# Layer-normalised causal quadratic attention plus a top-two mixture of experts

A Trainium2 kernel in raw Bass, and a series of changes to it. Each change is traced through the code, then its result is given.

The kernel runs 16 batches as a software pipeline: one iteration scores batch `i`, runs the experts of batch `i - 1` and projects batch `i + 1`, in 20 slots (`SLOTS`). TensorE does the matmuls and transposes and passes the three PSUM banks `ps_x` from one use to the next. ScalarE squares the scores and evacuates banks, GpSimd applies the causal mask, and VectorE splits operands, routes tokens and multiplies tiles. Batch 0's iteration also normalises and transposes the remaining pairs of batches and computes the routing logits, at slots set by constants such as `PAIR_SLOT` and `LOGIT_SLOT`. Crossings between engines are ordered by semaphores, most of whose awaited counts are computed from the batch, tile or slot number.

## The inputs

The reference program's inputs, by name, type and shape:

~~~text
L0_attn_hidden_states: float32 [16, 512, 128]
L0_attn_Wq: float32 [128, 256]
L0_attn_Wk: float32 [128, 256]
L0_attn_Wv: float32 [128, 128]
L0_attn_Wo: float32 [128, 128]
L0_ffn_gate_w: float32 [8, 128]
L0_ffn_lb_bias: float32 [8]
L0_ffn_expert_gate_w: float32 [8, 64, 128]
L0_ffn_expert_up_w: float32 [8, 64, 128]
L0_ffn_expert_down_w: float32 [8, 128, 64]
L0_ffn_shared_gate_w: float32 [128, 128]
L0_ffn_shared_up_w: float32 [128, 128]
L0_ffn_shared_down_w: float32 [128, 128]
~~~

## The kernel

This version passes the check below. Parts that the changes do not touch are left out, as marked.

~~~python
import concourse.bass as bass
from concourse import mybir
from contextlib import ExitStack
NB, S, D = 16, 512, 128
H, F, DV = 16, 16, 8
E, I = 8, 64
P = 128
NC = S // P
NT = NB * NC
GROUP = 4
NG = H // GROUP
UNITS = GROUP + 1
SLOTS = NG * UNITS
OCT = 8
NOCT = H // OCT
TILES = E * I // P + 1
HID = TILES * P
PARTS = 3
Q_SLOTS = (0, 1, 2, 0, 1, 0)
K_SLOTS = (0, 0, 0, 1, 1, 2)
KROWS = F * len(Q_SLOTS)
VW = 32
LN_EPS, TOP_EPS, ATT_EPS = 1e-5, 1e-8, 1e-9
MASKS = 2 * GROUP + 1
PAIRS, QUADS, HALVES = NB // 2, NB // 4, 2
X_GROUPS = ((0, 1), (1, 4), (4, PAIRS))
PAIR_SLOT = (None, 3, 4, 5, 9, 10, 11, 12)
LOGIT_SLOT = (4, 6, 11, 13)
V_SLOT, PROJECT_SLOTS = 1, (7, 8, 14, 15)
ROOT_SLOT = 8
SEL_SLOT = 1
SIGMOID_SLOT = (9, 15)
POOL_CHUNKS = (1, 1, 1)
WQ, WK, WV = 0, H * F, 2 * H * F
GATE = WV + H * DV
UP = GATE + HID
WCOLS = UP + HID
def moe_attention_program(nc, x, w_in, w_v, w_o, w_down, w_route, route_bias, out):
    fp32, bf16, fp32r, i32 = mybir.dt.float32, mybir.dt.bfloat16, mybir.dt.float32r, mybir.dt.int32
    ALU, ACT, AX = mybir.AluOpType, mybir.ActivationFunctionType, mybir.AxisListType
    ctx = ExitStack()
    with ctx:
        def sb(name, shape, dt=fp32):
            return ctx.enter_context(nc.sbuf_tensor(name, shape, dt))
        def sem(name):
            return ctx.enter_context(nc.semaphore(name))
        def scratch(name, shape, dt=fp32):
            return nc.dram_tensor(name, shape, dt, kind="Internal").ap()
# ... lines 49 to 87 left out
        ps_s = ctx.enter_context(nc.psum_tensor("ps_s", [P, 2, 1024], fp32))
        ps_av = ctx.enter_context(nc.psum_tensor("ps_av", [P, S], fp32))
        ps_x = [ctx.enter_context(nc.psum_tensor(f"ps_x{n}", [P, S], fp32)) for n in range(3)]
        (B_VT, B_G0, B_U0, B_G1, B_V, B_U1, B_G2, B_U2, B_G3, B_U3, B_G4, B_U4,
         B_Q0, B_K0, B_Q1, B_K1, B_OUT) = (ps_x[n % 3] for n in range(1, 18))
        B_G, B_U, B_P = (B_G0, B_G1, B_G2, B_G3, B_G4), (B_U0, B_U1, B_U2, B_U3, B_U4), (B_Q0, B_K0, B_Q1, B_K1)
# ... lines 94 to 126 left out
        STACK_DMAS = 2 * len(Q_SLOTS)
        xres_in, sums_out, num_in, den_in, recip_out, rec_in, y_out = (sem(n) for n in (
            "xres_in", "sums_out", "num_in", "den_in", "recip_out", "rec_in", "y_out"))
        block = ctx.enter_context(nc.Block())
        def batch_cols(b):
            return bass.ds(b * S, S) if not isinstance(b, int) else slice(b * S, b * S + S)
        def tile_bank(b, t):
# ... lines 134 to 136 left out
        def group_of(k):
            return next(g for g, (k0, k1) in enumerate(X_GROUPS) if k0 <= k < k1)
# ... lines 139 to 141 left out
        def rows_of(t, b):
            return t[bass.ds(b, 1)].rearrange("a (c p) d -> p (a c) d", p=P)
        @block.sync
        def _(sp):
            for g, (k0, k1) in enumerate(X_GROUPS):
                sp.dma_start(xnT[:, 2 * k0 * S:2 * k1 * S].rearrange("p (k d) -> p k d", d=D),
                             x[2 * k0:2 * k1].rearrange("b (c p) d -> p (b c) d", p=P)).then_inc(x_in[g], 16)
                if g == 0:
                    sp.dma_start(w_raw[:, 0:GATE], w_in[:, 0:GATE]).then_inc(wp_in, 16)
            for dst, src in ((wr_s[:, 0:E], w_route), (bias_s[:], route_bias.partition_broadcast(P)),
                             (w_raw[:, GATE:WCOLS], w_in[:, GATE:WCOLS]), (wv_s[:], w_v), (wo_s[:], w_o),
                             (wd_s[:], w_down)):
                sp.dma_start(dst, src).then_inc(w_in_sem, 16)
            def stacks(b, o):
                if not isinstance(b, int) or b > 0:
                    sp.wait_ge(scores_ready, (b - 1) * SLOTS + 2 * UNITS * (o + 1))
                    sp.sem_inc(turns, 1)
                for n, (stack, slots) in enumerate(((q_st, Q_SLOTS), (k_st, K_SLOTS))):
                    tile = 2 * o + n
                    for part, ready in enumerate((part0_ready, part1_ready, part2_ready)):
                        sp.wait_ge(ready, b * 4 + tile + 1)
                        sp.sem_inc(turns, 1)
                        for r in range(len(slots)):
                            if slots[r] == part:
                                sp.dma_start(stack[r * F:(r + 1) * F, o], qk_parts[:, tile, part]).then_inc(stack_in[o], 16)
            def load_chosen(b):
                for half in range(2):
                    src = sel_d[bass.ds(b, 1)].rearrange("a (j t) s -> t a j s", t=2)[half]
                    sp.dma_start(chosen[half * I:(half + 1) * I],
                                 src.to_broadcast([I, TILES - 1, S])).then_inc(chosen_in, 16)
            def iteration(i, attend, experts, project):
                f, n = i - 1, i + 1
                if attend:
                    stacks(i, 1)
                if experts:
                    if not isinstance(f, int) or f > 0:
                        sp.wait_ge(y_ready, f)
                        sp.sem_inc(turns, 1)
                    sp.dma_start(xres[:], rows_of(x, f)).then_inc(xres_in, 16)
                    if isinstance(i, int) and i == 1:
                        sp.wait_ge(selT_ready, 1)
                        sp.dma_start(sel_d.rearrange("(q b) e (c p) -> (b e c) q p", b=4, p=P), selT[:]).then_inc(sel_out, 16)
                        sp.wait_ge(sel_out, 16)
                        load_chosen(0)
                    sp.wait_ge(raw_ready, f * NG + NG)
                    for j in range(GROUP):
                        sp.dma_start(sums_d[:, j * NG:(j + 1) * NG, :],
                                     raw[32 * j:32 * j + DV + 1]).then_inc(sums_out, 16)
                    sp.wait_ge(sums_out, f * (16 * GROUP) + 16 * GROUP)
                    sp.dma_start(den[:], sums_d[DV].rearrange("h (k s) -> (h k) s", s=S // OCT)).then_inc(den_in, 16)
                    if not isinstance(f, int) or f > 0:
                        sp.wait_ge(num_sum, f)
                    sp.dma_start(num[:], sums_d[0:DV].rearrange("d h s -> h d s")).then_inc(num_in, 16)
                    sp.wait_ge(recip_ready, f + 1)
                    sp.dma_start(recip_d.rearrange("h (k s) -> (h k) s", s=S // OCT), denr[:]).then_inc(recip_out, 16)
                    sp.wait_ge(recip_out, f * 16 + 16)
                    if not isinstance(f, int) or f > 0:
                        sp.wait_ge(att_ready, f)
                    sp.dma_start(rec[:], recip_d.unsqueeze(1).to_broadcast([H, DV, S])).then_inc(rec_in, 16)
                if attend and experts:
                    sp.wait_ge(hid_masked, f * (TILES - 1) + TILES - 1)
                    sp.sem_inc(turns, 1)
                    load_chosen(i)
                if project:
                    stacks(n, 0)
                if experts:
                    sp.wait_ge(y_ready, f + 1)
                    sp.sem_inc(turns, 1)
                    sp.dma_start(rows_of(out, f), y[:]).then_inc(y_out, 16)
# ... lines 211 to 219 left out
        def _(pool):
            steps = {}
            def step(ins, s):
                steps[s.name] = steps.get(s.name, 0) + 1
                ins.then_inc(s, 1)
                pool.wait_ge(s, steps[s.name])
            nc.gpsimd.memset(wr_s[:, E:VW], 0.0).then_inc(const_step, 1)
            nc.gpsimd.memset(ident[:], 0.0).then_inc(const_step, 1)
            nc.gpsimd.memset(vp[:], 0.0).then_inc(const_step, 1)
            nc.gpsimd.memset(ones[:], 1.0).then_inc(const_step, 1)
            pool.wait_ge(const_step, 4)
            nc.gpsimd.affine_select(out=ident[:], in_=ident[:], compare_op=ALU.not_equal, fill=1.0, base=0,
                                    pattern=[[-1, P]], channel_multiplier=1).then_inc(consts, 1)
            nc.gpsimd.memset(vp[:, :, :, DV:DV + 1], 1.0).then_inc(consts, 1)
            nc.gpsimd.iota(order[:], pattern=[[-1, E]], base=E, channel_multiplier=0,
                           allow_small_or_imprecise_dtypes=True).then_inc(consts, 1)
            nc.gpsimd.iota(count_i[:], pattern=[[1, S // OCT]], base=0, channel_multiplier=S // OCT).then_inc(consts, 1)
            def mask(b, u):
                g, j = divmod(u, UNITS)
                w = wts[:, g % 2, j, :]
                pool.wait_ge(squares_ready, b * SLOTS + u + 1)
                pool.sem_inc(turns, 1)
                keep = dict(compare_op=ALU.is_ge, fill=0.0, base=0, channel_multiplier=-1)
                if j < GROUP:
                    v = w.rearrange("p (a n) -> p a n", a=2)[:, :, 0:P]
                    nc.gpsimd.affine_select(out=v, in_=v, pattern=[[0, 2], [1, P]], **keep).then_inc(masked, 1)
                    v = w[:, 1024 - P:1024]
                    nc.gpsimd.affine_select(out=v, in_=v, pattern=[[1, P]], **keep).then_inc(masked, 1)
                else:
                    v = w.rearrange("p (a n) -> p a n", a=GROUP)[:, :, 0:P]
                    nc.gpsimd.affine_select(out=v, in_=v, pattern=[[0, GROUP], [1, P]], **keep).then_inc(masked, 1)
            def normalise(k):
                pool.wait_ge(rstd_ready, group_of(k) + 1)
                if k >= 2:
                    pool.wait_ge(xt_ready, 2 * (k - 1))
                for b in (2 * k, 2 * k + 1):
                    for c in range(NC - POOL_CHUNKS[group_of(k)], NC):
                        row = b * NC + c
                        to = xn[b % 4][:, c, :]
                        step(nc.gpsimd.tensor_tensor(to, xnT[:, row * D:row * D + D],
                                                     mean[:, row:row + 1].to_broadcast([P, D]), ALU.subtract), xn_pool_step)
                        nc.gpsimd.tensor_tensor(to, to, rstd[:, row:row + 1].to_broadcast([P, D]),
                                                ALU.mult).then_inc(xn_pool, 1)
            normalise(0)
            pool.wait_ge(w_in_sem, 16 * 6)
            cols = slice(GATE, WCOLS)
            nc.gpsimd.tensor_copy(w_hi[:, cols], w_raw[:, cols]).then_inc(w_split_hi, 1)
            pool.wait_ge(w_split_hi, 1)
            nc.gpsimd.tensor_tensor(w_lo[:, cols], w_raw[:, cols], w_hi[:, cols].bitcast(fp32),
                                    ALU.subtract).then_inc(w_split, 1)
            def iteration(i):
                for u in range(SLOTS):
                    mask(i, u)
            for u in range(SLOTS):
                mask(0, u)
                for k in range(1, PAIRS):
                    if PAIR_SLOT[k] == u + 2:
                        normalise(k)
            with pool.Fori(1, NB) as i:
                iteration(i)
        @block.scalar
        def _(act):
            def root(g):
                rows = slice(2 * NC * X_GROUPS[g][0], 2 * NC * X_GROUPS[g][1])
                act.wait_ge(var_ready, g + 1)
                nc.scalar.activation(tmp[:, rows], var[:, rows], ACT.Sqrt).then_inc(sqrt_ready, 1)
            def transposed(k):
                for b in (2 * k, 2 * k + 1):
                    act.wait_ge(xt_ready, b + 1)
                    nc.scalar.activation(xnT[:, batch_cols(b)], ps_x[b % 2][:], ACT.Copy).then_inc(xnT_ready, 1)
            def quad_out(q):
                act.wait_ge(quad_ps, q + 1)
                nc.scalar.activation(quad_logits, ps_x[2][:], ACT.Copy).then_inc(quad_ready, 1)
            def logits_out(q):
                act.wait_ge(logits_ps, q + 1)
                nc.scalar.activation(
                    logit[:, 4 * q * NC:4 * (q + 1) * NC, :].rearrange("p (b c) e -> p c b e", c=NC),
                    ps_x[2][:].rearrange("p (c b w) -> p c b w", b=4, w=VW)[:, :, :, 0:E], ACT.Copy).then_inc(logits_ready, 1)
            def sigmoids(h):
                rows = slice(h * NT // HALVES, (h + 1) * NT // HALVES)
                act.wait_ge(biased, h + 1)
                nc.scalar.activation(score[:, rows, :], logit[:, rows, :], ACT.Sigmoid).then_inc(scores_e, 1)
            def square(b, u):
                g, j = divmod(u, UNITS)
                act.wait_ge(scores_ready, b * SLOTS + u + 1)
                if j == 0 and not (isinstance(b, int) and b == 0 and g < 2):
                    act.wait_ge(av_ready, b * NG + g - 1)
                nc.scalar.activation(wts[:, g % 2, j, :], ps_s[:, u % 2, :], ACT.Square, bias=1.0,
                                     scale=0.25).then_inc(squares_ready, 1)
            def sums_out_of_psum(b, g):
                act.wait_ge(av_ready, b * NG + g + 1)
                if g == 0 and not (isinstance(b, int) and b == 0):
                    act.wait_ge(sums_out, b * (16 * GROUP))
                nc.scalar.activation(raw[:, g, :], ps_av[:], ACT.Copy).then_inc(raw_ready, 1)
            def silu(b, j):
                act.wait_ge(gate_ps, b * TILES + j + 1)
                if j >= 2:
                    act.wait_ge(hid_ready, b * TILES + j - 1)
                elif not (isinstance(b, int) and b == 0):
                    act.wait_ge(hid_ready, b * TILES)
                elif j == 0:
                    act.wait_ge(table_ready, 1)
                nc.scalar.activation(sil[:, j % 2, :], B_G[j][:], ACT.Silu).then_inc(silu_ready, 1)
            def part0(b, t):
                act.wait_ge(qk_ps, b * 4 + t + 1)
                if not (isinstance(b, int) and b == 0):
                    act.wait_ge(stack_in[t // 2], b * (16 * STACK_DMAS))
                nc.scalar.activation(qk_parts[:, t, 0, :], tile_bank(b, t), ACT.Copy).then_inc(part0_ready, 1)
            def v_out(b):
                act.wait_ge(v_ps, b + 1)
                if not (isinstance(b, int) and b == 0):
                    act.wait_ge(av_ready, b * NG)
                else:
                    act.wait_ge(consts, 4)
                nc.scalar.activation(vp[:].rearrange("p c h w -> p (c h) w")[:, :, 0:DV],
                                     B_V[:].rearrange("p (k d) -> p k d", d=DV), ACT.Copy).then_inc(vp_ready, 1)
            def iteration(i, attend, experts, project):
                f, n = i - 1, i + 1
                first, final = (isinstance(i, int) and i == k for k in (0, NB))
                if final:
                    sums_out_of_psum(f, NG - 1)
                project_slots = PROJECT_SLOTS if first else (11, 12, 13, 14)
                for u in range(SLOTS):
                    if attend:
                        square(i, u)
                    if first:
                        for q, slot in enumerate(LOGIT_SLOT):
                            if u == slot:
                                quad_out(q)
                            if u == slot + 1:
                                logits_out(q)
                        if u in PAIR_SLOT:
                            transposed(PAIR_SLOT.index(u))
                        if u in SIGMOID_SLOT:
                            sigmoids(SIGMOID_SLOT.index(u))
                    if u == SEL_SLOT and isinstance(i, int) and i == 1:
                        act.wait_ge(selT_ps, 1)
                        nc.scalar.activation(selT[:].rearrange("p q n -> p (q n)"), ps_x[0][:],
                                             ACT.Copy).then_inc(selT_ready, 1)
                    if experts and u in (1, 3, 5, 7, 9):
                        silu(f, (u - 1) // 2)
                    if u == 4 and experts and not final:
                        sums_out_of_psum(f, NG - 1)
                    if u == (V_SLOT if first else 4) and attend:
                        v_out(i)
                    if first and u == ROOT_SLOT:
                        root(2)
                    if attend and u in (9, 14, 19):
                        if first and u == 9:
                            act.wait_ge(w_split, 1)
                        sums_out_of_psum(i, u // UNITS - 1)
                    if project and u in project_slots:
                        part0(n, project_slots.index(u))
# ... lines 373 to 377 left out
            iteration(0, True, False, True)
            act.wait_ge(logits_ps, QUADS)
            nc.scalar.activation(sil[:, 0, 0:1], ones[:, 0:1], ACT.Silu).then_inc(table_ready, 1)
            iteration(1, True, True, True)
            with act.Fori(2, NB - 1) as i:
# ... lines 383 to 386 left out
        def _(dve):
            steps = {}
            def step(ins, s):
                steps[s.name] = steps.get(s.name, 0) + 1
                ins.then_inc(s, 1)
                dve.wait_ge(s, steps[s.name])
            def split_weights(cols, hi_sem, lo_sem):
                nc.vector.tensor_copy(w_hi[:, cols], w_raw[:, cols]).then_inc(hi_sem, 1)
                dve.wait_ge(hi_sem, 1)
                nc.vector.tensor_tensor(w_lo[:, cols], w_raw[:, cols], w_hi[:, cols].bitcast(fp32),
                                        ALU.subtract).then_inc(lo_sem, 1)
            def statistics(k):
                for c in range(k * 2 * NC, (k + 1) * 2 * NC):
                    nc.vector.bn_stats(stat[:, c, :], xnT[:, c * D:(c + 1) * D]).then_inc(stats_step, 1)
# ... lines 401 to 419 left out
            def normalise(k):
                if k >= 2:
                    dve.wait_ge(xt_ready, 2 * (k - 1))
                for b in (2 * k, 2 * k + 1):
                    for c in range(NC - POOL_CHUNKS[group_of(k)]):
                        row = b * NC + c
                        nc.vector.tensor_scalar(xn[b % 4][:, c, :], xnT[:, row * D:row * D + D], mean[:, row:row + 1],
                                                rstd[:, row:row + 1], ALU.subtract, ALU.mult).then_inc(xn_ready, 1)
            def split_x(b, hi, lo, hi_sem, lo_sem):
                nc.vector.tensor_scalar(hi[:], xnT[:, batch_cols(b)], 1.0, None, ALU.mult).then_inc(hi_sem, 1)
                dve.wait_ge(hi_sem, b + 1)
                nc.vector.tensor_tensor(lo[:], xnT[:, batch_cols(b)], hi[:].bitcast(fp32),
                                        ALU.subtract).then_inc(lo_sem, 1)
            def split_tile(b, t):
                r = rest[:, t % 2, :]
                dve.wait_ge(part0_ready, b * 4 + t + 1)
                if t >= 2:
                    dve.wait_ge(part2_ready, b * 4 + t - 1)
                elif not (isinstance(b, int) and b == 0):
                    dve.wait_ge(part2_ready, b * 4 + t - 1)
                nc.vector.tensor_tensor(r, tile_bank(b, t), qk_parts[:, t, 0, :], ALU.subtract).then_inc(rest_ready, 1)
                dve.wait_ge(rest_ready, b * 4 + t + 1)
                nc.vector.tensor_copy(qk_parts[:, t, 1, :], r).then_inc(part1_ready, 1)
                dve.wait_ge(part1_ready, b * 4 + t + 1)
                nc.vector.tensor_tensor(qk_parts[:, t, 2, :], r, qk_parts[:, t, 1, :],
                                        ALU.subtract).then_inc(part2_ready, 1)
            def hidden(b, j):
                dve.wait_ge(up_ps, b * TILES + j + 1)
                dve.wait_ge(silu_ready, b * TILES + j + 1)
                if j == 0 and not (isinstance(b, int) and b == 0):
                    dve.wait_ge(out_ps, b)
                nc.vector.tensor_tensor(hid[:, j, :], B_U[j][:], sil[:, j % 2, :], ALU.mult).then_inc(hid_ready, 1)
            def mask_hidden(b, j):
                if j == 0:
                    dve.wait_ge(chosen_in, b * 32 + 32)
                dve.wait_ge(hid_ready, b * TILES + j + 1)
                nc.vector.tensor_tensor(hid[:, j, :], hid[:, j, :], chosen[:, j, :], ALU.mult).then_inc(hid_masked, 1)
            def copy_xv(b):
                if not isinstance(b, int) or b > 0:
                    dve.wait_ge(v_ps, b)
                nc.vector.tensor_scalar(xv[:], xnT[:, batch_cols(b)], 1.0, None, ALU.mult).then_inc(xv_ready, 1)
            def add_route_bias(h):
                dve.wait_ge(logits_ready, (h + 1) * QUADS // HALVES)
                rows = slice(h * NT // HALVES, (h + 1) * NT // HALVES)
                nc.vector.tensor_tensor(logit[:, rows, :], logit[:, rows, :],
                                        bias_s[:].unsqueeze(1).to_broadcast([P, NT // HALVES, E]),
                                        ALU.add).then_inc(biased, 1)
            def routing(h):
                dve.wait_ge(scores_e, h + 1)
                dve.wait_ge(consts, 4)
                rows = slice(h * NT // HALVES, (h + 1) * NT // HALVES)
                wide = [P, NT // HALVES, E]
                o = order[:].unsqueeze(1).to_broadcast(wide)
                sc, first_one, second_one, r = (t[:, rows, :] for t in (score, one1, one2, rt))
                best1, best2, top = (t[:, rows] for t in (m1, m2, t1))
                def b3(t):
                    return t.unsqueeze(2).to_broadcast(wide)
                def best(m, one):
                    step(nc.vector.tensor_reduce(m, sc, AX.X, ALU.max), route_step)
                    step(nc.vector.tensor_tensor(r, sc, b3(m), ALU.is_equal), route_step)
                    step(nc.vector.tensor_tensor(r, r, o, ALU.mult), route_step)
                    step(nc.vector.tensor_reduce(top, r, AX.X, ALU.max), route_step)
                    step(nc.vector.tensor_tensor(one, r, b3(top), ALU.is_equal), route_step)
                best(best1, first_one)
                step(nc.vector.scalar_tensor_tensor(sc, first_one, -4.0, sc, ALU.mult, ALU.add), route_step)
                best(best2, second_one)
                step(nc.vector.tensor_tensor(r, first_one, second_one, ALU.add), route_step)
                nc.vector.tensor_scalar(
                    sel[:, h * NB // HALVES:(h + 1) * NB // HALVES].rearrange("p b e c -> p b c e"),
                    r.rearrange("p (b c) e -> p b c e", c=NC), 1.0, None, ALU.mult).then_inc(sel_ready, 1)
            def route_weights(h):
                rows = slice(h * NT // HALVES, (h + 1) * NT // HALVES)
                first_one, second_one, r = (t[:, rows, :] for t in (one1, one2, rt))
                best1, best2, total = (t[:, rows] for t in (m1, m2, sw))
                def b3(t):
                    return t.unsqueeze(2).to_broadcast([P, NT // HALVES, E])
# ... lines 496 to 505 left out
            def mean_weights():
                dve.wait_ge(wmean_ps, 1)
                nc.vector.tensor_copy(wmean[:], B_Q1[:, 0:2 * E].rearrange("p (a e) -> p a e", a=2)).then_inc(wmean_copied, 1)
                dve.wait_ge(wmean_copied, 1)
                step(nc.vector.tensor_scalar(wmean[:, 1, :], wmean[:, 1, :], 1.0, None, ALU.max), route_step)
                step(nc.vector.reciprocal(wmean[:, 1, :], wmean[:, 1, :]), route_step)
                step(nc.vector.tensor_tensor(wmean[:, 0, :], wmean[:, 0, :], wmean[:, 1, :], ALU.mult), route_step)
            def weigh_down():
                dve.wait_ge(w_in_sem, 16 * 6)
                for e in range(E):
                    r = slice(I * (e % 2), I * (e % 2) + I)
                    nc.vector.tensor_scalar(wd_s[r, e // 2, :], wd_s[r, e // 2, :], wmean[r, 0, e:e + 1], None,
                                            ALU.mult).then_inc(wd_ready, 1)
            def token_counts():
                dve.wait_ge(consts, 4)
                step(nc.vector.tensor_single_scalar(count_i[:], count_i[:], S - 1, ALU.bitwise_and), route_step)
                step(nc.vector.tensor_copy(count[:], count_i[:]), route_step)
                step(nc.vector.tensor_scalar(count[:], count[:], 1.0, None, ALU.add), route_step)
            def prepare_group(g):
                dve.wait_ge(x_in[g], 16)
                for k in range(*X_GROUPS[g]):
                    statistics(k)
                if g == 2:
                    add_route_bias(0)
                mean_and_rstd(g)
                for k in range(*X_GROUPS[g]):
                    normalise(k)
                    if g == 2 and k - X_GROUPS[2][0] < 2:
                        split_tile(1, k - X_GROUPS[2][0])
            def iteration(i, attend, experts, project):
                f, n = i - 1, i + 1
                second = isinstance(i, int) and i == 1
                if project:
                    dve.wait_ge(qk_ps, n * 4)
                    split_x(n, xb_hi, xb_lo, xb_hi_ready, xb_ready)
                if experts:
                    dve.wait_ge(vt_ps, f + 1)
                    nc.vector.tensor_tensor_scan(cum[:], ones[:], B_VT[:], 0.0, ALU.mult, ALU.add).then_inc(cum_ready, 1)
                    for j in range(TILES - 1):
                        if second and j < HALVES:
                            route_weights(j)
                        hidden(f, j)
                        if j > 0:
                            mask_hidden(f, j - 1)
                    dve.wait_ge(den_in, f * 16 + 16)
                    if not isinstance(f, int) or f > 0:
                        dve.wait_ge(recip_out, f * 16)
                    nc.vector.scalar_tensor_tensor(den[:], den[:], 2 * ATT_EPS, count[:], ALU.add,
                                                   ALU.add).then_inc(den_sum, 1)
                    dve.wait_ge(den_sum, f + 1)
                    nc.vector.reciprocal(denr[:], den[:]).then_inc(recip_ready, 1)
                    hidden(f, TILES - 1)
                    mask_hidden(f, TILES - 2)
                if attend:
                    if experts:
                        dve.wait_ge(up_ps, f * TILES + TILES)
                    split_x(i, xa_hi, xa_lo, xa_hi_ready, xa_ready)
                if not experts:
                    prepare_group(2)
                    routing(0)
                    add_route_bias(1)
                    split_tile(1, 2)
                    split_tile(1, 3)
                    routing(1)
                if project and experts:
                    split_tile(n, 0)
                    if second:
                        mean_weights()
                    if second:
                        weigh_down()
                    split_tile(n, 1)
                if experts:
                    dve.wait_ge(num_in, f * 16 + 16)
                    dve.wait_ge(cum_ready, f + 1)
                    nc.vector.tensor_tensor(cum[:], num[:], cum[:], ALU.add).then_inc(num_sum, 1)
                    dve.wait_ge(num_sum, f + 1)
                    dve.wait_ge(rec_in, f * 16 + 16)
                    if not isinstance(f, int) or f > 0:
                        dve.wait_ge(out_ps, f)
                    nc.vector.tensor_tensor(att[:], cum[:], rec[:], ALU.mult).then_inc(att_ready, 1)
                if project:
                    if experts:
                        split_tile(n, 2)
                        split_tile(n, 3)
                    copy_xv(n)
                if experts:
                    dve.wait_ge(out_ps, f + 1)
                    dve.wait_ge(xres_in, f * 16 + 16)
                    if not isinstance(f, int) or f > 0:
                        dve.wait_ge(y_out, f * 16)
                    nc.vector.tensor_tensor(y[:], B_OUT[:].rearrange("p (c d) -> p c d", d=D), xres[:],
                                            ALU.add).then_inc(y_ready, 1)
            dve.wait_ge(x_in[0], 16)
# ... lines 599 to 602 left out
            split_weights(slice(0, GATE), wp_hi, wp_split)
            dve.wait_ge(xnT_ready, 1)
            split_x(0, xb_hi, xb_lo, xb_hi_ready, xb_ready)
            copy_xv(0)
# ... lines 607 to 617 left out
        def _(pe):
            pe.wait_ge(consts, 4)
            def transpose_pair(k):
                if k >= 1:
                    pe.wait_ge(xnT_ready, 2 * k)
                for b in (2 * k, 2 * k + 1):
                    pe.wait_ge(xn_ready, normalised(b, False))
                    pe.wait_ge(xn_pool, normalised(b, True))
                    for c in range(NC):
                        last = nc.tensor.transpose(ps_x[b % 2][:, c * P:(c + 1) * P], xn[b % 4][:, c, :], ident[:])
                    last.then_inc(xt_ready, 1)
            def routing_logits(q):
                pe.wait_ge(xnT_ready, 4 * q + 4)
                if q == 0:
                    pe.wait_ge(w_in_sem, 16 * 6)
                else:
                    pe.wait_ge(logits_ready, q)
                for j in range(4):
                    last = nc.tensor.matmul(ps_x[2][32 * j:32 * j + VW, :], wr_s[:], xnT[:, batch_cols(4 * q + j)],
                                            start=True, stop=True)
                last.then_inc(quad_ps, 1)
            def transpose_logits(q):
                pe.wait_ge(quad_ready, q + 1)
                for c in range(NC):
                    last = nc.tensor.transpose(ps_x[2][:, c * P:(c + 1) * P], quad_logits[:, c * P:(c + 1) * P], ident[:])
                last.then_inc(logits_ps, 1)
            def three(bank, col, hi, lo, stop=True):
                nc.tensor.matmul(bank, w_hi[:, col:col + P], hi[:], start=True, stop=False)
                nc.tensor.matmul(bank, w_lo[:, col:col + P], hi[:], start=False, stop=False)
                return nc.tensor.matmul(bank, w_hi[:, col:col + P], lo[:], start=False, stop=stop)
            def project_tile(b, t):
                o, n = divmod(t, 2)
                col = (WQ, WK)[n] + o * P
                three(tile_bank(b, t), col, xb_hi, xb_lo).then_inc(qk_ps, 1)
            def scores(b, u):
                g, j = divmod(u, UNITS)
# ... lines 654 to 656 left out
                if u % (2 * UNITS) == 0:
                    pe.wait_ge(stack_in[o], b * (16 * STACK_DMAS) + 16 * STACK_DMAS)
                def chunk(head, key, dst):
                    h = head % OCT
# ... lines 661 to 667 left out
                else:
                    for jj in range(GROUP):
                        last = chunk(g * GROUP + jj, 2, ps[:, jj * 256:(jj + 1) * 256])
                last.then_inc(scores_ready, 1)
            AV = ((0, 0, 512), (1, 512, 896), (3, 896, 1024), (2, None, None))
            def weighted(b, g, n):
                key, lo, hi = AV[n]
                if n == 0:
                    pe.wait_ge(masked, b * (NG * MASKS) + (g + 1) * MASKS)
                    if not (isinstance(b, int) and b == 0 and g == 0):
                        pe.wait_ge(raw_ready, b * NG + g)
                    if g == 0:
                        pe.wait_ge(vp_ready, b + 1)
                for j in range(GROUP):
                    w = wts[:, g % 2, j, lo:hi] if key != 2 else wts[:, g % 2, GROUP, j * 256:(j + 1) * 256]
                    last = nc.tensor.matmul(ps_av[32 * j:32 * j + VW, key * P:S], vp[:, key, g * GROUP + j, :], w,
                                            start=(n == 0), stop=(n == 3))
                if n == 3:
                    last.then_inc(av_ready, 1)
            def gate(b, j):
                three(B_G[j][:], GATE + j * P, xa_hi, xa_lo).then_inc(gate_ps, 1)
            def up(b, j):
                three(B_U[j][:], UP + j * P, xa_hi, xa_lo).then_inc(up_ps, 1)
            def down_chunk(b, c):
                tok = slice(c * P, (c + 1) * P)
# ... lines 693 to 695 left out
            def attention_out(b):
                pe.wait_ge(att_ready, b + 1)
                for c in range(NC):
                    tok = slice(c * P, (c + 1) * P)
                    last = nc.tensor.matmul(B_OUT[:, tok], att[:, tok], wo_s[:], start=False, stop=(c == NC - 1),
                                            skip_group_check=True)
                last.then_inc(out_ps, 1)
            def iteration(i, attend, experts, project):
                f, n = i - 1, i + 1
# ... lines 705 to 709 left out
                for u in range(SLOTS):
# ... lines 711 to 713 left out
                    if experts:
                        if u == 0:
                            pe.wait_ge(xa_ready, f + 1)
                            if not final:
                                pe.wait_ge(rest_ready, i * 4 + 4)
                            three(B_VT[:], WV, xa_hi, xa_lo).then_inc(vt_ps, 1)
                        if u == 1:
                            pe.wait_ge(y_ready, f)
                            gate(f, 0)
                        if u == 2:
                            if final:
                                pe.wait_ge(hid_ready, f * TILES)
                            else:
                                pe.wait_ge(rest_ready, i * 4 + 3)
                            if second:
                                pe.wait_ge(selT_ready, 1)
                            up(f, 0)
                        if u == 3:
                            pe.wait_ge(cum_ready, f + 1)
                            gate(f, 1)
                    if first:
                        for q, slot in enumerate(LOGIT_SLOT):
                            if u == slot:
                                if q == 0:
                                    pe.wait_ge(vp_ready, 1)
                                if q == 2:
                                    pe.wait_ge(rest_ready, 4 + 2)
                                routing_logits(q)
                            if u == slot + 1:
                                transpose_logits(q)
                        if u in PAIR_SLOT:
                            if PAIR_SLOT.index(u) == X_GROUPS[2][0]:
                                pe.wait_ge(rest_ready, 4 + 1)
                            transpose_pair(PAIR_SLOT.index(u))
                    if u == (V_SLOT if first else 4) and attend:
                        if not first:
                            pe.wait_ge(silu_ready, f * TILES + 1)
                        pe.wait_ge(xv_ready, i + 1)
                        for c in range(NC):
                            last = nc.tensor.matmul(B_V[:, c * P:(c + 1) * P], xv[:, c * P:(c + 1) * P], wv_s[:],
                                                    start=True, stop=True)
                        last.then_inc(v_ps, 1)
                    if experts:
                        if u == 5:
                            pe.wait_ge(hid_ready, f * TILES + 1)
# ... lines 759 to 761 left out
                        if u == 6:
                            if attend:
                                pe.wait_ge(vp_ready, i + 1)
                            else:
                                pe.wait_ge(silu_ready, f * TILES + 1)
# ... lines 767 to 779 left out
                    if project and u in project_slots:
                        t = project_slots.index(u)
                        if t == 1 and second:
                            pe.wait_ge(per_e_ready, HALVES)
                            pe.wait_ge(hid_ready, TILES)
                            for h in range(HALVES):
                                last = nc.tensor.matmul(B_Q1[:, 0:2 * E], ones[:, 0:P],
                                                        per_e[:, h].rearrange("p a e -> p (a e)"),
                                                        start=(h == 0), stop=(h == HALVES - 1))
                            last.then_inc(wmean_ps, 1)
                        if t == 0:
                            pe.wait_ge(xb_ready, n + 1)
                            if experts:
                                pe.wait_ge(hid_ready, f * TILES + 4)
                            else:
                                pe.wait_ge(xnT_ready, 2 * X_GROUPS[1][1])
                        if t == 1:
                            if experts:
                                pe.wait_ge(silu_ready, f * TILES + 5)
                            else:
                                pe.wait_ge(logits_ready, 2)
                        if t == 2:
                            if experts:
                                pe.wait_ge(hid_ready, f * TILES + 5)
                                if second:
                                    pe.wait_ge(wmean_copied, 1)
                            else:
                                pe.wait_ge(xnT_ready, NB)
                        if t == 3:
                            pe.wait_ge(rest_ready, n * 4 + 1)
                        project_tile(n, t)
                    if experts and u >= 15 and u < 15 + NC:
                        if u == 15:
                            if project:
                                pe.wait_ge(rest_ready, n * 4 + 2)
                            if second:
                                pe.wait_ge(wd_ready, E)
                            pe.wait_ge(hid_ready, f * TILES + TILES)
                            pe.wait_ge(hid_masked, f * (TILES - 1) + TILES - 1)
                        down_chunk(f, u - 15)
                    if j > 0:
                        if g == 0 and experts and not final:
                            weighted(f, NG - 1, j - 1)
                        elif g > 0 and attend:
                            weighted(i, g - 1, j - 1)
                    if second and u == SEL_SLOT:
                        pe.wait_ge(sel_ready, HALVES)
                        pe.wait_ge(rest_ready, i * 4 + 3)
                        for q in range(QUADS):
                            last = nc.tensor.transpose(
                                ps_x[0][:, q * P:(q + 1) * P],
                                sel[:, 4 * q:4 * q + 4].rearrange("p b e c -> p (b e c)"), ident[:])
                        last.then_inc(selT_ps, 1)
                    if experts and u == SLOTS - 1:
                        attention_out(f)
            transpose_pair(0)
            pe.wait_ge(wp_split, 1)
            pe.wait_ge(xb_ready, 1)
            for t in range(4):
                project_tile(0, t)
            pe.wait_ge(rest_ready, 4)
            iteration(0, True, False, True)
            iteration(1, True, True, True)
# ... lines 843 to 864 left out
def kernel(**inputs):
# ... lines 866 to 871 left out
    for name, a in _layouts(inputs).items():
        a = _np.ascontiguousarray(a)
        arrays[f"in_{name}"] = a
        args.append(nc.dram_tensor(f"in_{name}", a.shape, _mybir.dt.from_np(a.dtype), kind="ExternalInput").ap())
    out = nc.dram_tensor("out", (NB, S, D), _mybir.dt.float32, kind="ExternalOutput").ap()
# ... lines 877 to 880 left out
~~~

## The check

Each version is built for the chip and then run in the instruction-level simulator with its race detector on. The run must end, and the outputs must be finite and agree with the reference within bounds. A version can fail by a data race (a PSUM bank conflict among them), a semaphore race, a deadlock, NaN or inf, wrong values, a read of memory that it has not written, or a refusal by the build. The simulator fills memory that was never written with NaN and refuses most reads of bytes that still belong to an earlier tile.

## Change 1, to the kernel above

~~~diff
--- before.py
+++ after.py
@@ -24,12 +24,12 @@
 MASKS = 2 * GROUP + 1
 PAIRS, QUADS, HALVES = NB // 2, NB // 4, 2
 X_GROUPS = ((0, 1), (1, 4), (4, PAIRS))
-PAIR_SLOT = (None, 3, 4, 5, 9, 10, 11, 12)
-LOGIT_SLOT = (4, 6, 11, 13)
-V_SLOT, PROJECT_SLOTS = 1, (7, 8, 14, 15)
-ROOT_SLOT = 8
+PAIR_SLOT = (None, 1, 2, 3, 8, 9, 10, 11)
+LOGIT_SLOT = (2, 4, 10, 12)
+V_SLOT, PROJECT_SLOTS = 0, (6, 7, 13, 14)
+ROOT_SLOT = 5
 SEL_SLOT = 1
-SIGMOID_SLOT = (9, 15)
+SIGMOID_SLOT = (12, 14)
 POOL_CHUNKS = (1, 1, 1)
 WQ, WK, WV = 0, H * F, 2 * H * F
 GATE = WV + H * DV
@@ -261,6 +261,15 @@
                         nc.gpsimd.tensor_tensor(to, to, rstd[:, row:row + 1].to_broadcast([P, D]),
                                                 ALU.mult).then_inc(xn_pool, 1)
             normalise(0)
+            def split_x(b, hi, lo, hi_sem, lo_sem, count):
+                pool.wait_ge(xnT_ready, b + 1)
+                nc.gpsimd.tensor_copy(hi[:], xnT[:, batch_cols(b)]).then_inc(hi_sem, 1)
+                pool.wait_ge(hi_sem, count)
+                nc.gpsimd.tensor_tensor(lo[:], xnT[:, batch_cols(b)], hi[:].bitcast(fp32),
+                                        ALU.subtract).then_inc(lo_sem, 1)
+            split_x(0, xa_hi, xa_lo, xa_hi_ready, xa_ready, 1)
+            pool.wait_ge(qk_ps, 4)
+            split_x(1, xb_hi, xb_lo, xb_hi_ready, xb_ready, 2)
             pool.wait_ge(w_in_sem, 16 * 6)
             cols = slice(GATE, WCOLS)
             nc.gpsimd.tensor_copy(w_hi[:, cols], w_raw[:, cols]).then_inc(w_split_hi, 1)
@@ -525,17 +534,17 @@
                 dve.wait_ge(x_in[g], 16)
                 for k in range(*X_GROUPS[g]):
                     statistics(k)
-                if g == 2:
-                    add_route_bias(0)
                 mean_and_rstd(g)
                 for k in range(*X_GROUPS[g]):
                     normalise(k)
                     if g == 2 and k - X_GROUPS[2][0] < 2:
                         split_tile(1, k - X_GROUPS[2][0])
+                if g == 2:
+                    add_route_bias(0)
             def iteration(i, attend, experts, project):
                 f, n = i - 1, i + 1
                 second = isinstance(i, int) and i == 1
-                if project:
+                if project and experts:
                     dve.wait_ge(qk_ps, n * 4)
                     split_x(n, xb_hi, xb_lo, xb_hi_ready, xb_ready)
                 if experts:
@@ -556,9 +565,8 @@
                     nc.vector.reciprocal(denr[:], den[:]).then_inc(recip_ready, 1)
                     hidden(f, TILES - 1)
                     mask_hidden(f, TILES - 2)
-                if attend:
-                    if experts:
-                        dve.wait_ge(up_ps, f * TILES + TILES)
+                if attend and experts:
+                    dve.wait_ge(up_ps, f * TILES + TILES)
                     split_x(i, xa_hi, xa_lo, xa_hi_ready, xa_ready)
                 if not experts:
                     prepare_group(2)
~~~

The change shifts most of batch 0's side work to earlier slots, moves two start-up `split_x` calls from VectorE to GpSimd, and puts `add_route_bias(0)` after group 2's normalise loop. Two things are to be checked: whether GpSimd's test `PAIR_SLOT[k] == u + 2` issues `normalise(k)` for every pair whose `xn_pool` count `transpose_pair` awaits, and whether `biased` can reach 1 without needing work queued behind `sigmoids(0)`.

GpSimd's loop tests `if PAIR_SLOT[k] == u + 2:` with `u` starting at 0, so 2 is the smallest slot it can match. `PAIR_SLOT[1]` is now 1, so GpSimd never calls `normalise(1)`. With `POOL_CHUNKS` at 1, VectorE writes chunks 0 to 2 only; chunk 3 of `xn[2]` and `xn[3]` gets no writer for batches 2 and 3. Their next writer, `normalise(3)`, waits for `xt_ready` 4, which pair 1 itself raises.

The count does not stop TensorE. `xn_pool` rises once per batch: `normalise(0)` makes it 2. `normalise(2)`, issued after `mask(0, 0)`, waits on other engines only for `rstd_ready` 2 and `xt_ready` 2, and makes it 4, the total for batches 0 to 3. `transpose_pair(1)` then reads `xn[2][:, 3, :]`, which was never written, and carries NaN into the last 128 columns of `ps_x[0]`.

VectorE raises `biased` after `normalise(7)`, which waits for `xt_ready` 12 from pair 5 at slot 9, and after `logits_ready` 2 from slot 5. `sigmoids(0)` stands at slot 12, so that place holds.

Verdict: it produces NaN or inf.

Result: the version produced NaN or inf.

~~~text
NonfiniteError: ps_x0 has 16384 nan elements, 25%
~~~

## Change 2, to the kernel above

~~~diff
--- before.py
+++ after.py
@@ -24,12 +24,12 @@
 MASKS = 2 * GROUP + 1
 PAIRS, QUADS, HALVES = NB // 2, NB // 4, 2
 X_GROUPS = ((0, 1), (1, 4), (4, PAIRS))
-PAIR_SLOT = (None, 3, 4, 5, 9, 10, 11, 12)
-LOGIT_SLOT = (4, 6, 11, 13)
-V_SLOT, PROJECT_SLOTS = 1, (7, 8, 14, 15)
-ROOT_SLOT = 8
+PAIR_SLOT = (None, 0, 1, 2, 8, 9, 10, 11)
+LOGIT_SLOT = (1, 3, 10, 12)
+V_SLOT, PROJECT_SLOTS = 5, (6, 7, 13, 14)
+ROOT_SLOT = 5
 SEL_SLOT = 1
-SIGMOID_SLOT = (9, 15)
+SIGMOID_SLOT = (8, 14)
 POOL_CHUNKS = (1, 1, 1)
 WQ, WK, WV = 0, H * F, 2 * H * F
 GATE = WV + H * DV
@@ -153,17 +153,14 @@
                              (wd_s[:], w_down)):
                 sp.dma_start(dst, src).then_inc(w_in_sem, 16)
             def stacks(b, o):
+                sp.wait_ge(part2_ready, b * 4 + 2 * o + 2)
+                sp.sem_inc(turns, 1)
                 if not isinstance(b, int) or b > 0:
                     sp.wait_ge(scores_ready, (b - 1) * SLOTS + 2 * UNITS * (o + 1))
-                    sp.sem_inc(turns, 1)
-                for n, (stack, slots) in enumerate(((q_st, Q_SLOTS), (k_st, K_SLOTS))):
-                    tile = 2 * o + n
-                    for part, ready in enumerate((part0_ready, part1_ready, part2_ready)):
-                        sp.wait_ge(ready, b * 4 + tile + 1)
-                        sp.sem_inc(turns, 1)
-                        for r in range(len(slots)):
-                            if slots[r] == part:
-                                sp.dma_start(stack[r * F:(r + 1) * F, o], qk_parts[:, tile, part]).then_inc(stack_in[o], 16)
+                for r in range(len(Q_SLOTS)):
+                    rows = slice(r * F, (r + 1) * F)
+                    sp.dma_start(q_st[rows, o], qk_parts[:, 2 * o, Q_SLOTS[r]]).then_inc(stack_in[o], 16)
+                    sp.dma_start(k_st[rows, o], qk_parts[:, 2 * o + 1, K_SLOTS[r]]).then_inc(stack_in[o], 16)
             def load_chosen(b):
                 for half in range(2):
                     src = sel_d[bass.ds(b, 1)].rearrange("a (j t) s -> t a j s", t=2)[half]
@@ -270,9 +267,11 @@
             def iteration(i):
                 for u in range(SLOTS):
                     mask(i, u)
+            for k in range(*X_GROUPS[1]):
+                normalise(k)
             for u in range(SLOTS):
                 mask(0, u)
-                for k in range(1, PAIRS):
+                for k in range(*X_GROUPS[2]):
                     if PAIR_SLOT[k] == u + 2:
                         normalise(k)
             with pool.Fori(1, NB) as i:
@@ -317,8 +316,6 @@
                     act.wait_ge(hid_ready, b * TILES + j - 1)
                 elif not (isinstance(b, int) and b == 0):
                     act.wait_ge(hid_ready, b * TILES)
-                elif j == 0:
-                    act.wait_ge(table_ready, 1)
                 nc.scalar.activation(sil[:, j % 2, :], B_G[j][:], ACT.Silu).then_inc(silu_ready, 1)
             def part0(b, t):
                 act.wait_ge(qk_ps, b * 4 + t + 1)
@@ -565,15 +562,14 @@
                     routing(0)
                     add_route_bias(1)
                     split_tile(1, 2)
-                    split_tile(1, 3)
                     routing(1)
                 if project and experts:
                     split_tile(n, 0)
                     if second:
                         mean_weights()
+                    split_tile(n, 1)
                     if second:
                         weigh_down()
-                    split_tile(n, 1)
                 if experts:
                     dve.wait_ge(num_in, f * 16 + 16)
                     dve.wait_ge(cum_ready, f + 1)
@@ -586,7 +582,7 @@
                 if project:
                     if experts:
                         split_tile(n, 2)
-                        split_tile(n, 3)
+                    split_tile(n, 3)
                     copy_xv(n)
                 if experts:
                     dve.wait_ge(out_ps, f + 1)
@@ -720,6 +716,14 @@
                         if u == 1:
                             pe.wait_ge(y_ready, f)
                             gate(f, 0)
+                            if second:
+                                pe.wait_ge(sel_ready, HALVES)
+                                pe.wait_ge(rest_ready, i * 4 + 3)
+                                for q in range(QUADS):
+                                    last = nc.tensor.transpose(
+                                        ps_x[0][:, q * P:(q + 1) * P],
+                                        sel[:, 4 * q:4 * q + 4].rearrange("p b e c -> p (b e c)"), ident[:])
+                                last.then_inc(selT_ps, 1)
                         if u == 2:
                             if final:
                                 pe.wait_ge(hid_ready, f * TILES)
@@ -734,8 +738,6 @@
                     if first:
                         for q, slot in enumerate(LOGIT_SLOT):
                             if u == slot:
-                                if q == 0:
-                                    pe.wait_ge(vp_ready, 1)
                                 if q == 2:
                                     pe.wait_ge(rest_ready, 4 + 2)
                                 routing_logits(q)
@@ -746,7 +748,9 @@
                                 pe.wait_ge(rest_ready, 4 + 1)
                             transpose_pair(PAIR_SLOT.index(u))
                     if u == (V_SLOT if first else 4) and attend:
-                        if not first:
+                        if first:
+                            pe.wait_ge(logits_ready, 2)
+                        else:
                             pe.wait_ge(silu_ready, f * TILES + 1)
                         pe.wait_ge(xv_ready, i + 1)
                         for c in range(NC):
@@ -797,7 +801,7 @@
                             if experts:
                                 pe.wait_ge(silu_ready, f * TILES + 5)
                             else:
-                                pe.wait_ge(logits_ready, 2)
+                                pe.wait_ge(vp_ready, 1)
                         if t == 2:
                             if experts:
                                 pe.wait_ge(hid_ready, f * TILES + 5)
@@ -822,14 +826,6 @@
                             weighted(f, NG - 1, j - 1)
                         elif g > 0 and attend:
                             weighted(i, g - 1, j - 1)
-                    if second and u == SEL_SLOT:
-                        pe.wait_ge(sel_ready, HALVES)
-                        pe.wait_ge(rest_ready, i * 4 + 3)
-                        for q in range(QUADS):
-                            last = nc.tensor.transpose(
-                                ps_x[0][:, q * P:(q + 1) * P],
-                                sel[:, 4 * q:4 * q + 4].rearrange("p b e c -> p (b e c)"), ident[:])
-                        last.then_inc(selT_ps, 1)
                     if experts and u == SLOTS - 1:
                         attention_out(f)
             transpose_pair(0)
~~~

The change shifts batch 0's side work to other slots, merges the waits in `stacks`, reorders some VectorE and TensorE steps, and drops the `table_ready` wait. Two things are to be checked: whether `silu(0, 0)` writes `sil` only after the one-column Silu write there has completed, and whether `ps_x[2]` passes from routing logits to `B_V` to `project_tile(1, 1)` with each earlier read finished.

After batch 0's iteration ScalarE issues `nc.scalar.activation(sil[:, 0, 0:1], ones[:, 0:1], ACT.Silu).then_inc(table_ready, 1)`. At slot 1 of the next iteration `silu(0, 0)` writes all of `sil[:, 0, :]`, column 0 included. With `b` and `j` both 0 neither remaining branch applies, so its only wait is `gate_ps` 1.

The first write raises `table_ready` alone, and the deleted line was the wait on it. Between the writes ScalarE waits for `scores_ready`, `av_ready` and `selT_ps`, all TensorE counts; `gate(f, 0)` itself stands behind `xa_ready`, `rest_ready` and `squares_ready` 20, and none of these counts needs the one-column write to have completed. No semaphore joins the two writes: a data race on `sil`. The Trainium skill's ScalarE page gives consecutive ACTIVATEs about 93 ns of overlap, and two 1024-column squares and a 512-column copy lie between, so on that figure a chip would likely keep the order; the detector requires a semaphore.

For `ps_x[2]`, `logits_out(1)` at slot 4 makes `logits_ready` 2, awaited at `V_SLOT` 5. `v_out(0)` makes `vp_ready` 1, awaited before `project_tile(1, 1)` at slot 7. That place holds.

Verdict: it fails with a data race.

Result: the version failed with a data race.

~~~text
RaceCondition: Single-core race (core 0)
WRITE(sil) without proper synchronization with prior op WRITE(sil) which is Activation instruction #62, but this WRITE is only synchronized with Activation instructions through #60.
Prior Instruction I-738 : ACT Activation wait:S[logits_ps]>=4 out=[dt.float32@sil_set:[[1024, 128], [1, 1]]] in=[dt.float32@ones_set:[[512, 128], [1, 1]], 0, 1, 0] func=ActivationFunctionType.Silu  update:S[table_ready]++1
Current Instruction I-747 : ACT Activation wait:S[gate_ps]>=1 out=[dt.float32@sil_set:[[1024, 128], [1, 512]]] in=[dt.float32@ps_x2_set:[[512, 128], [1, 512]], 0, 1, 0] func=ActivationFunctionType.Silu  update:S[silu_ready]++1
~~~

## Change 3, to the kernel above

~~~diff
--- before.py
+++ after.py
@@ -24,12 +24,12 @@
 MASKS = 2 * GROUP + 1
 PAIRS, QUADS, HALVES = NB // 2, NB // 4, 2
 X_GROUPS = ((0, 1), (1, 4), (4, PAIRS))
-PAIR_SLOT = (None, 3, 4, 5, 9, 10, 11, 12)
-LOGIT_SLOT = (4, 6, 11, 13)
-V_SLOT, PROJECT_SLOTS = 1, (7, 8, 14, 15)
-ROOT_SLOT = 8
+PAIR_SLOT = (None, 2, 3, 4, 8, 9, 10, 11)
+LOGIT_SLOT = (3, 5, 10, 12)
+V_SLOT, PROJECT_SLOTS = 1, (6, 7, 13, 14)
+ROOT_SLOT = 6
 SEL_SLOT = 1
-SIGMOID_SLOT = (9, 15)
+SIGMOID_SLOT = (9, 14)
 POOL_CHUNKS = (1, 1, 1)
 WQ, WK, WV = 0, H * F, 2 * H * F
 GATE = WV + H * DV
@@ -261,6 +261,15 @@
                         nc.gpsimd.tensor_tensor(to, to, rstd[:, row:row + 1].to_broadcast([P, D]),
                                                 ALU.mult).then_inc(xn_pool, 1)
             normalise(0)
+            def split_x(b, hi, lo, hi_sem, lo_sem, count):
+                pool.wait_ge(xnT_ready, b + 1)
+                nc.gpsimd.tensor_copy(hi[:], xnT[:, batch_cols(b)]).then_inc(hi_sem, 1)
+                pool.wait_ge(hi_sem, count)
+                nc.gpsimd.tensor_tensor(lo[:], xnT[:, batch_cols(b)], hi[:].bitcast(fp32),
+                                        ALU.subtract).then_inc(lo_sem, 1)
+            split_x(0, xa_hi, xa_lo, xa_hi_ready, xa_ready, 1)
+            pool.wait_ge(qk_ps, 4)
+            split_x(1, xb_hi, xb_lo, xb_hi_ready, xb_ready, 2)
             pool.wait_ge(w_in_sem, 16 * 6)
             cols = slice(GATE, WCOLS)
             nc.gpsimd.tensor_copy(w_hi[:, cols], w_raw[:, cols]).then_inc(w_split_hi, 1)
@@ -545,8 +554,6 @@
                         if second and j < HALVES:
                             route_weights(j)
                         hidden(f, j)
-                        if j > 0:
-                            mask_hidden(f, j - 1)
                     dve.wait_ge(den_in, f * 16 + 16)
                     if not isinstance(f, int) or f > 0:
                         dve.wait_ge(recip_out, f * 16)
@@ -556,9 +563,8 @@
                     nc.vector.reciprocal(denr[:], den[:]).then_inc(recip_ready, 1)
                     hidden(f, TILES - 1)
                     mask_hidden(f, TILES - 2)
-                if attend:
-                    if experts:
-                        dve.wait_ge(up_ps, f * TILES + TILES)
+                if attend and experts:
+                    dve.wait_ge(up_ps, f * TILES + TILES)
                     split_x(i, xa_hi, xa_lo, xa_hi_ready, xa_ready)
                 if not experts:
                     prepare_group(2)
~~~

The change shifts batch 0's side work to earlier slots, adds two start-up `split_x` calls on GpSimd, and removes the `mask_hidden(f, j - 1)` call from the expert loop. Two things are to be checked: whether GpSimd's `split_x` into `xb_hi` and `xb_lo` follows the last TensorE read of batch 0's values, and whether `hid_masked` gains `TILES - 1` per batch, with each routed `hid` tile multiplied by `chosen`.

`pool.wait_ge(qk_ps, 4)` stands before GpSimd's split of batch 1. Each `project_tile(0, t)` raises `qk_ps` from its last matmul, and the Trainium skill's TensorE page states that matmuls complete in program order, so all batch-0 reads of `xb_hi` and `xb_lo` are over. TensorE is safe here.

VectorE, however, still writes the same buffers. In batch 0's iteration `project` is true and `if project:` is unchanged, so VectorE also runs `split_x(n, xb_hi, xb_lo, xb_hi_ready, xb_ready)` with `n` 1. `xb_hi_ready` is 1 from batch 0, and both engines now add one. VectorE's `dve.wait_ge(hi_sem, b + 1)` asks for 2, which GpSimd's increment alone can supply while VectorE's own write is unfinished. Its subtract then reads `xb_hi` unordered with that write: a data race.

With `TILES` 5, only `mask_hidden(f, TILES - 2)` remains, so `hid_masked` gains 1 per batch and tiles 0 to 2 stay unmasked. TensorE waits for 4 at slot 15 of iteration 1, while VectorE's next increment lies behind `out_ps` 1 from slot 19. That deadlock comes an iteration after the race.

Verdict: it fails with a data race.

Result: the version failed with a data race.

~~~text
RaceCondition: Single-core race (core 0)
READ(xb_hi) without proper synchronization with prior op WRITE(xb_hi) which is DVE instruction #99, but this READ is only synchronized with DVE instructions through #86.
Prior Instruction I-1333 : DVE TensorScalarPtr wait:S[qk_ps]>=4 out=[dt.float32r@xb_hi_set:[[512, 128], [1, 512]]] in=[dt.float32@xnT_set+512:[[8192, 128], [1, 512]], 1] op0=AluOpType.mult reverse0=False op1=AluOpType.bypass reverse1=False apply_transpose=False is_tensor_scalar_addr=False is_scalar_tensor_tensor=False is_tensor_tensor_scan=False negate_second_output=False  update:S[xb_hi_ready]++1
[cut]
~~~

## Change 4, to the kernel above

~~~diff
--- before.py
+++ after.py
@@ -24,12 +24,12 @@
 MASKS = 2 * GROUP + 1
 PAIRS, QUADS, HALVES = NB // 2, NB // 4, 2
 X_GROUPS = ((0, 1), (1, 4), (4, PAIRS))
-PAIR_SLOT = (None, 3, 4, 5, 9, 10, 11, 12)
-LOGIT_SLOT = (4, 6, 11, 13)
-V_SLOT, PROJECT_SLOTS = 1, (7, 8, 14, 15)
-ROOT_SLOT = 8
+PAIR_SLOT = (None, 2, 3, 4, 8, 9, 10, 11)
+LOGIT_SLOT = (3, 5, 10, 12)
+V_SLOT, PROJECT_SLOTS = 1, (6, 7, 13, 14)
+ROOT_SLOT = 6
 SEL_SLOT = 1
-SIGMOID_SLOT = (9, 15)
+SIGMOID_SLOT = (9, 14)
 POOL_CHUNKS = (1, 1, 1)
 WQ, WK, WV = 0, H * F, 2 * H * F
 GATE = WV + H * DV
@@ -261,6 +261,15 @@
                         nc.gpsimd.tensor_tensor(to, to, rstd[:, row:row + 1].to_broadcast([P, D]),
                                                 ALU.mult).then_inc(xn_pool, 1)
             normalise(0)
+            def split_x(b, hi, lo, hi_sem, lo_sem, count):
+                pool.wait_ge(xnT_ready, b + 1)
+                nc.gpsimd.tensor_copy(hi[:], xnT[:, batch_cols(b)]).then_inc(hi_sem, 1)
+                pool.wait_ge(hi_sem, count)
+                nc.gpsimd.tensor_tensor(lo[:], xnT[:, batch_cols(b)], hi[:].bitcast(fp32),
+                                        ALU.subtract).then_inc(lo_sem, 1)
+            split_x(0, xa_hi, xa_lo, xa_hi_ready, xa_ready, 1)
+            pool.wait_ge(qk_ps, 4)
+            split_x(1, xb_hi, xb_lo, xb_hi_ready, xb_ready, 2)
             pool.wait_ge(w_in_sem, 16 * 6)
             cols = slice(GATE, WCOLS)
             nc.gpsimd.tensor_copy(w_hi[:, cols], w_raw[:, cols]).then_inc(w_split_hi, 1)
@@ -525,17 +534,17 @@
                 dve.wait_ge(x_in[g], 16)
                 for k in range(*X_GROUPS[g]):
                     statistics(k)
-                if g == 2:
-                    add_route_bias(0)
                 mean_and_rstd(g)
                 for k in range(*X_GROUPS[g]):
                     normalise(k)
+                    if k == X_GROUPS[2][0]:
+                        add_route_bias(0)
                     if g == 2 and k - X_GROUPS[2][0] < 2:
                         split_tile(1, k - X_GROUPS[2][0])
             def iteration(i, attend, experts, project):
                 f, n = i - 1, i + 1
                 second = isinstance(i, int) and i == 1
-                if project:
+                if project and experts:
                     dve.wait_ge(qk_ps, n * 4)
                     split_x(n, xb_hi, xb_lo, xb_hi_ready, xb_ready)
                 if experts:
@@ -556,9 +565,8 @@
                     nc.vector.reciprocal(denr[:], den[:]).then_inc(recip_ready, 1)
                     hidden(f, TILES - 1)
                     mask_hidden(f, TILES - 2)
-                if attend:
-                    if experts:
-                        dve.wait_ge(up_ps, f * TILES + TILES)
+                if attend and experts:
+                    dve.wait_ge(up_ps, f * TILES + TILES)
                     split_x(i, xa_hi, xa_lo, xa_hi_ready, xa_ready)
                 if not experts:
                     prepare_group(2)
~~~

The change shifts batch 0's side work to earlier slots, moves two start-up `split_x` calls to GpSimd, and places `add_route_bias(0)` after group 2's first `normalise`. Two things are to be checked: whether `xb_hi_ready` and `xb_ready`, now raised by both VectorE and GpSimd, still mark the batch each waiter expects, and whether `biased` reaches 1 without needing work queued behind `sigmoids(0)`.

At start-up VectorE brings `xb_hi_ready` and `xb_ready` to 1 for batch 0. GpSimd's split of batch 1 follows `qk_ps` 4, which TensorE raises behind `pe.wait_ge(xb_ready, 1)`, so batch 0's values are written and read by then. `if project and experts:` keeps VectorE out during iteration 0; GpSimd alone makes both counts 2, and `pe.wait_ge(xb_ready, n + 1)` awaits 2 for `n` 1. VectorE's next split, batch 2, waits for `qk_ps` 8, which lies past that TensorE wait, and then makes and awaits 3. Each count names one batch. For `xa_hi` and `xa_lo`, VectorE's first split, batch 1, waits for `up_ps` 5, which TensorE raises behind its wait for `xa_ready` 1 from GpSimd.

For `biased`, `add_route_bias(0)` follows `normalise(4)`, which waits for `xt_ready` 6 from pairs 0 to 2, the last at slot 3. Group 2's `root(2)` stands at slot 6, and `logits_out(1)` makes `logits_ready` 2 at slot 6. `sigmoids(0)` waits at slot 9.

Ahead of it in ScalarE's queue, `transposed(4)` at slot 8 needs `transpose_pair(4)`, which waits for `rest_ready` 5. That comes from `split_tile(1, 0)`, right after `add_route_bias(0)`, fed by `part0` at slot 6. `transposed(5)`, just ahead of `sigmoids(0)` at slot 9, needs `normalise(5)`, which awaits `xt_ready` 8 from slot 4. No circle forms.

Verdict: it passes the check.

Result: the version passed the check.

## Change 5, on top of change 4

~~~diff
--- before.py
+++ after.py
@@ -564,24 +564,23 @@
                     dve.wait_ge(den_sum, f + 1)
                     nc.vector.reciprocal(denr[:], den[:]).then_inc(recip_ready, 1)
                     hidden(f, TILES - 1)
-                    mask_hidden(f, TILES - 2)
-                if attend and experts:
-                    dve.wait_ge(up_ps, f * TILES + TILES)
+                if attend:
+                    if experts:
+                        dve.wait_ge(up_ps, f * TILES + TILES)
                     split_x(i, xa_hi, xa_lo, xa_hi_ready, xa_ready)
                 if not experts:
                     prepare_group(2)
                     routing(0)
                     add_route_bias(1)
                     split_tile(1, 2)
-                    split_tile(1, 3)
                     routing(1)
                 if project and experts:
                     split_tile(n, 0)
                     if second:
                         mean_weights()
+                    split_tile(n, 1)
                     if second:
                         weigh_down()
-                    split_tile(n, 1)
                 if experts:
                     dve.wait_ge(num_in, f * 16 + 16)
                     dve.wait_ge(cum_ready, f + 1)
@@ -594,7 +593,7 @@
                 if project:
                     if experts:
                         split_tile(n, 2)
-                        split_tile(n, 3)
+                    split_tile(n, 3)
                     copy_xv(n)
                 if experts:
                     dve.wait_ge(out_ps, f + 1)
~~~

The change removes `mask_hidden(f, TILES - 2)`, runs VectorE's `split_x` into `xa_hi` and `xa_lo` whenever `attend` holds, and reorders `split_tile` calls around `routing(1)` and `weigh_down`. Two things are to be checked: whether `hid_masked` reaches the `TILES - 1` per batch that SP and TensorE await, and whether batch 0's `xa_hi` and `xa_lo` have one writer, with `xa_ready` counting one per batch.

`TILES` is 5. The loop `for j in range(TILES - 1):` calls `mask_hidden(f, j - 1)` for `j` 1 to 3, so `hid_masked` gains 3 per batch and tile 3 is never multiplied by `chosen`. TensorE at slot 15 of iteration 1 waits for 4. The fourth increment would come from VectorE's next iteration, behind `out_ps` 1, which `attention_out(0)` raises at slot 19, behind that same wait. This is a deadlock, but it lies in iteration 1.

Iteration 0 breaks earlier. In the version it starts from, GpSimd runs `split_x(0, xa_hi, xa_lo, xa_hi_ready, xa_ready, 1)`. Batch 0's iteration has `attend` true and `experts` false, so the new `if attend:` makes VectorE split batch 0 into the same buffers with no wait beforehand.

Both engines raise `xa_hi_ready`. VectorE's `dve.wait_ge(hi_sem, b + 1)` asks for 1, which GpSimd's copy alone can supply while VectorE's own write of `xa_hi` is unfinished. VectorE's subtract then reads `xa_hi` unordered with that write: a data race. `xa_ready` also reaches 2 for batch 0, the count TensorE awaits for batch 1.

Verdict: it fails with a data race.

Result: the version failed with a data race.

~~~text
RaceCondition: Single-core race (core 0)
READ(xa_hi) without proper synchronization with prior op WRITE(xa_hi) which is DVE instruction #99, but this READ is only synchronized with DVE instructions through #86.
Prior Instruction I-1332 : DVE TensorScalarPtr out=[dt.float32r@xa_hi_set:[[512, 128], [1, 512]]] in=[dt.float32@xnT_set:[[8192, 128], [1, 512]], 1] op0=AluOpType.mult reverse0=False op1=AluOpType.bypass reverse1=False apply_transpose=False is_tensor_scalar_addr=False is_scalar_tensor_tensor=False is_tensor_tensor_scan=False negate_second_output=False  update:S[xa_hi_ready]++1
Current Instruction I-1334 : DVE TensorTensor wait:S[xa_hi_ready]>=1 out=[dt.float32r@xa_lo_set:[[512, 128], [1, 512]]] in=[dt.float32@xnT_set:[[8192, 128], [1, 512]], dt.float32@xa_hi_set:[[512, 128], [1, 512]]] op=AluOpType.subtract  update:S[xa_ready]++1
~~~
